# A change to a kernel

A Trainium2 kernel in Tile for eight cores. Each change is traced through the code before it is run; then its result is given, and at the end why.

## The inputs

From the reference program:

~~~python
kernel_name = 'mk_macaron_d1_jaxref_r4_767e16'
_drawn_inputs = setup_float32
def setup_float32(seed: int=0):
    np.random.seed(seed)
    _w = jnp.asarray
    def _L0_attn_setup():
        import jax, jax.numpy as jnp
        import numpy as np
        EMBED = 256
        HEADS = 16
        key = jax.random.key(0)
        ks = jax.random.split(key, 6)
        N, S = (1, 1024)
        half = EMBED // 2
        x = jax.random.normal(ks[0], (N, S, EMBED), dtype=jnp.float32)
        Wq = jax.random.normal(ks[1], (half, half), dtype=jnp.float32) * 0.02
        Wk = jax.random.normal(ks[2], (half, half), dtype=jnp.float32) * 0.02
        Wv = jax.random.normal(ks[3], (half, half), dtype=jnp.float32) * 0.02
        Wo = jax.random.normal(ks[4], (EMBED, half), dtype=jnp.float32) * 0.02
        bo = jnp.zeros((EMBED,), dtype=jnp.float32)
        return {'x': x, 'Wq': Wq, 'Wk': Wk, 'Wv': Wv, 'Wo': Wo, 'bo': bo}
    _L0_attn_in = _L0_attn_setup()
    def _L0_ffn_setup():
        import jax, jax.numpy as jnp
        import numpy as np
        B, N, D = (4, 512, 256)
        SPARSITY = 0.01
        key = jax.random.key(0)
        k1, k2, k3 = jax.random.split(key, 3)
        x = jax.random.normal(k1, (B, N, D), dtype=jnp.float32)
        spatial = jax.random.normal(k2, (D, D), dtype=jnp.float32) * 0.02
        freq = jnp.fft.fft(spatial, axis=-1)
        k = int(D * SPARSITY)
        mag = jnp.abs(freq)
        kth = jax.lax.top_k(mag, k)[0][:, -1:]
        w_sparse = jnp.where(mag >= kth, freq, 0.0 + 0j)
        bias = jax.random.normal(k3, (D,), dtype=jnp.float32) * 0.01
        return {'x': x, 'w_freq_real': jnp.real(w_sparse).astype(jnp.float32), 'w_freq_imag': jnp.imag(w_sparse).astype(jnp.float32), 'bias': bias}
    _L0_ffn_in = _L0_ffn_setup()
    _d = {'L0_attn_x': _L0_attn_in['x'], 'L0_attn_Wq': _L0_attn_in['Wq'], 'L0_attn_Wk': _L0_attn_in['Wk'], 'L0_attn_Wv': _L0_attn_in['Wv'], 'L0_attn_Wo': _L0_attn_in['Wo'], 'L0_attn_bo': _L0_attn_in['bo'], 'L0_ffn_w_freq_real': _L0_ffn_in['w_freq_real'], 'L0_ffn_w_freq_imag': _L0_ffn_in['w_freq_imag'], 'L0_ffn_bias': _L0_ffn_in['bias']}
    _x0 = _d['L0_attn_x']
    _d['L0_attn_x'] = jax.random.normal(jax.random.fold_in(jax.random.key(0), 1), (8, 512, 256), dtype=_x0.dtype)
    del _x0
    return _d
def setup_float32(seed=0):
    import zlib
    import numpy as np
    out = dict(_drawn_inputs(seed))
    spreads = {'L0_attn_bo': (0.0, 0.1)}
    factors = {'L0_attn_Wq': 8.0,
     'L0_attn_Wk': 8.0,
     'L0_attn_Wv': 8.0,
     'L0_attn_Wo': 8.0,
     'L0_ffn_bias': 6.884}
    for name, (base, spread) in spreads.items():
        noise = np.random.default_rng([zlib.crc32(name.encode()), seed]).standard_normal(out[name].shape)
        drawn = base * np.exp(spread * noise) if base else spread * noise
        out[name] = jnp.asarray(drawn.astype(out[name].dtype))
    for name, factor in factors.items():
        out[name] = (out[name] * factor).astype(out[name].dtype)
    return out
def setup_inputs():
    return {k: jnp.asarray(v).astype(jnp.bfloat16) for k, v in setup_float32(0).items()}
~~~

## The kernel

This version passes the check below.

~~~python
import numpy as np
import ml_dtypes
import concourse.bass as bass
import concourse.tile as tile
from concourse import mybir
BF = mybir.dt.bfloat16
F32 = mybir.dt.float32
ALU = mybir.AluOpType
ACTF = mybir.ActivationFunctionType
PSUM = bass.MemoryType.PSUM
S, D, HD = 512, 256, 128
EPS = 1e-5
BANK = 2048
SAFE_LO, SAFE_HI = 2.0**-90, 2.0**90
def input_shard_spec():
    return {"L0_attn_x": (("core_a", "core_b", "hbm"), None, None)}
def _dft_table():
    n = np.arange(256)
    th = 2.0 * np.pi * ((n[:128, None] * n[None, :]) % 256) / 256.0
    c, s = np.cos(th), np.sin(th)
    cz = c.copy()
    cz[0] = 0.0
    (ce, co), (se, so), (ze, zo) = ((m[:, 0::2], m[:, 1::2]) for m in (c, s, cz))
    return np.concatenate([ce, se, -ce, co, so, -co, -so, ze, zo], axis=1).astype(ml_dtypes.bfloat16)
def _small_table():
    p = np.arange(128)
    diags = [np.diag(((p % 32) // 8 == j).astype(np.float64)) for j in range(4)]
    rows = np.zeros((128, 256))
    rows[0, :] = 0.5
    rows[1, 128:] = 1.0
    first = np.zeros((128, 256))
    first[0, :] = 1.0
    return np.concatenate([np.eye(128), rows, first] + diags, axis=1).astype(ml_dtypes.bfloat16)
def kernel(tc, ins, outs):
    nc = tc.nc
    x_in, out = ins["L0_attn_x"], outs[0]
    dft = nc.inline_tensor(_dft_table(), "dft_table")
    small = nc.inline_tensor(_small_table(), "small_table")
    head_rows = nc.inline_tensor(np.repeat(np.eye(16), 8, axis=0).astype(np.float32), "head_rows")
    groups = [list(range(8))]
    ET = mybir.EngineType
    with (
        tc.sbuf_pool(name="const", bufs=1) as cp,
        tc.sbuf_pool(name="work", bufs=1) as wp,
        tc.sbuf_pool(name="ptiles", bufs=10) as pp,
        tc.sbuf_pool(name="tail", bufs=2) as tp,
        tc.sbuf_pool(name="exact", bufs=1) as xp,
        tc.tile_pool(name="psum", bufs=1, space=PSUM) as ps,
        tc.manual_schedule(engines={ET.PE, ET.Activation, ET.DVE, ET.Pool}),
    ):
        def bank(name, b, shape, dtype=F32):
            return ps.tile(shape, dtype, name=name, offset=b * BANK)
        nc.scalar.preload_act_table_set("natural_log_exp_and_others")
        cs = cp.tile([128, 9, 128], BF, name="cs")
        w = [cp.tile([128, 2, D], BF, name=f"w{i}") for i in range(2)]
        xs = [cp.tile([128, 2, D], BF, name=f"xs{h}") for h in range(2)]
        sm = cp.tile([128, 1152], BF, name="sm")
        rows = cp.tile([128, D], BF, name="rows")
        warm = cp.tile([128, 512], BF, name="warm")
        nc.vector.memset(warm[:], 0.0)
        nc.vector.memset(rows[:], 0.0)
        xv = x_in[0].rearrange("(t p) d -> p t d", p=128)
        dfv = dft.rearrange("p (b c) -> p b c", c=128)
        nc.sync.dma_start(out=w[0][:], in_=ins["L0_ffn_w_freq_real"].rearrange("(t p) o -> p t o", p=128))
        nc.scalar.dma_start(out=w[1][:], in_=ins["L0_ffn_w_freq_imag"].rearrange("(t p) o -> p t o", p=128))
        nc.sync.dma_start(out=cs[:, 0:3, :], in_=dfv[:, 0:3, :])
        nc.scalar.dma_start(out=cs[:, 3:6, :], in_=dfv[:, 3:6, :])
        nc.sync.dma_start(out=xs[0][:], in_=xv[:, 0:2, :])
        nc.scalar.dma_start(out=sm[:, 0:640], in_=small[:, 0:640])
        nc.scalar.dma_start(out=xs[1][:], in_=xv[:, 2:4, :])
        nc.sync.dma_start(out=cs[:, 6:9, :], in_=dfv[:, 6:9, :])
        nc.gpsimd.dma_start(out=rows[0:1, :], in_=ins["L0_ffn_bias"][None, :])
        nc.gpsimd.dma_start(out=rows[1:2, :], in_=ins["L0_attn_bo"][None, :])
        wqkv = cp.tile([128, 3, HD], BF, name="wqkv")
        for i, n in enumerate(["L0_attn_Wq", "L0_attn_Wk", "L0_attn_Wv"]):
            nc.gpsimd.dma_start(out=wqkv[:, i, :], in_=ins[n][:, :])
        bo_c = cp.tile([128, 2], BF, name="bo_c")
        nc.gpsimd.dma_start(out=bo_c[:], in_=ins["L0_attn_bo"].rearrange("(t p) -> p t", p=128))
        nc.sync.dma_start(out=sm[:, 640:1152], in_=small[:, 640:1152])
        wo = cp.tile([128, 2, HD], BF, name="wo")
        nc.sync.dma_start(out=wo[:], in_=ins["L0_attn_Wo"].rearrange("(t p) h -> p t h", p=128))
        bias_b = cp.tile([128, D], BF, name="bias_b")
        nc.sync.dma_start(out=bias_b[:], in_=ins["L0_ffn_bias"][None, :].to_broadcast((128, D)))
        ident = sm[:, 0:128]
        selectors = (sm[:, 128:256], sm[:, 256:384])
        first_row = sm[:, 384:640]
        diags = sm[:, 640:1152]
        eps_t = cp.tile([128, 1], F32, name="eps_t")
        nc.vector.memset(eps_t[:], EPS)
        nhalf = cp.tile([128, 2], F32, name="nhalf")
        nc.vector.memset(nhalf[:], -0.5)
        off = cp.tile([128, 128], BF, name="off")
        off_last = cp.tile([128, 64], BF, name="off_last")
        ones = cp.tile([128, 128], BF, name="ones")
        nc.vector.memset(ones[:], 1.0)
        mean = cp.tile([128, 128], BF, name="mean")
        nc.vector.memset(mean[:], 1.0 / 256)
        rowc = cp.tile([128, D], BF, name="rowc")
        nc.vector.memset(rowc[:], 0.0)
        vm = [cp.tile([128, 4, 2, HD], BF, name=f"vm{i}") for i in range(2)]
        om = cp.tile([128, 4, HD], BF, name="om")
        for i in range(2):
            nc.vector.memset(vm[i][:], 0.0)
        nc.vector.memset(om[:], 0.0)
        for j in range(4):
            nc.vector.memset(om[:, j, :].rearrange("p (c e) -> p c e", e=32)[:, :, 8 * j : 8 * j + 8], 1.0)
        hb = cp.tile([128, D], F32, name="hb")
        z1 = [wp.tile([128, D], BF, name=f"z1_{t}") for t in range(4)]
        z1t = [wp.tile([128, 2, 256], BF, name=f"z1t{h}") for h in range(2)]
        mm_w = [wp.tile([128, D], BF, name=f"mm_w{i}") for i in range(2)]
        womat = wp.tile([128, 2 * D], BF, name="womat")
        womat_c = wp.tile([128, D], BF, name="womat_c")
        means = wp.tile([128, 2], F32, name="means")
        nmean = cp.tile([128, 128], BF, name="nmean")
        nc.gpsimd.memset(nmean[:], -1.0 / 256)
        wqm = wp.tile([128, 512], BF, name="wqm")
        wkvt = wp.tile([128, 2, HD], BF, name="wkvt")
        mmc = [wp.tile([128, D], BF, name=f"mmc{i}") for i in range(2)]
        fold = [[wp.tile([128, D], BF, name=f"fold{i}{e}") for e in range(2)] for i in range(2)]
        xc = [wp.tile([128, D], BF, name=f"xc{t}") for t in range(4)]
        sq = [wp.tile([128, 2, 128], BF, name=f"sq{t}") for t in range(2)] + [wp.tile([128, 2, 256], BF, name="sq2")]
        rsb = [wp.tile([128, 128], F32, name=f"rsb{i}") for i in range(2)]
        bo_f = cp.tile([128, 2], F32, name="bo_f")
        xtb = [wp.tile([128, 2, 256], BF, name=f"xtb{h}") for h in range(2)]
        ones_f = cp.tile([128, 128], F32, name="ones_f")
        nc.gpsimd.memset(ones_f[:], 1.0)
        pks0 = wp.tile([128, 128], F32, name="pks0")
        ve2 = wp.tile([128, 2], F32, name="ve2")
        rs2 = wp.tile([128, 2], F32, name="rs2")
        diag2 = [wp.tile([128, 128], F32, name=f"diag2{n}") for n in range(2)]
        negm = wp.tile([1, 1], F32, name="negm")
        m256 = cp.tile([1, 128], F32, name="m256")
        nc.gpsimd.memset(m256[:], -256.0)
        rmf = wp.tile([128, 3], F32, name="rmf")
        rm = wp.tile([128, 2], BF, name="rm")
        xm = wp.tile([128, 4], F32, name="xm")
        junk0 = wp.tile([1, D], BF, name="junk0")
        at = [wp.tile([128, 512], BF, name=f"at{i}") for i in range(2)]
        x1ct = wp.tile([128, 2, S], BF, name="x1ct")
        z2t = [wp.tile([128, n], BF, name=f"z2t_{i}") for i, n in enumerate((128, 128, 256))]
        kt_s = [wp.tile([128, n], BF, name=f"kt_{i}") for i, n in enumerate((128, 128, 256))]
        qm = [wp.tile([128, 4, 128], BF, name=f"qm{b}") for b in range(4)]
        mv1 = [wp.tile([128, 2, 2], F32, name=f"mv1_{h}") for h in range(2)]
        rs1 = [wp.tile([128, 2], F32, name=f"rs1_{h}") for h in range(2)]
        def z2t_of(t):
            return z2t[t][:] if t < 2 else z2t[2][:, (t - 2) * 128 : (t - 1) * 128]
        def k_of(t):
            return kt_s[t][:] if t < 2 else kt_s[2][:, (t - 2) * 128 : (t - 1) * 128]
        def rstd(dst, var, on_act=True):
            if on_act:
                nc.scalar.activation(dst, var, ACTF.Ln, bias=eps_t[0 : dst.shape[0], :])
                nc.scalar.activation(dst, dst, ACTF.Exp, scale=-0.5)
            else:
                nc.gpsimd.tensor_scalar(out=dst, in0=var, scalar1=EPS, scalar2=1.0, op0=ALU.add, op1=ALU.mult)
                nc.gpsimd.tensor_tensor(out=dst, in0=dst, in1=nhalf[0 : dst.shape[0], 0 : dst.shape[1]], op=ALU.pow)
        def stats(dst, src, name):
            st = wp.tile([128, 6], F32, name=name)
            nc.vector.bn_stats(out=st[:], in_=src)
            return lambda: nc.vector.bn_aggr(out=dst, in_=st[:])
        def xhat(t):
            h, n = divmod(t, 2)
            nc.vector.tensor_scalar(
                out=z1[t][:], in0=xs[h][:, n, :], scalar1=mv1[h][:, n, 0:1], scalar2=rs1[h][:, n : n + 1],
                op0=ALU.subtract, op1=ALU.mult,
            )
        def mm(out_, lhsT, rhs, start, stop, **kw):
            nc.tensor.matmul(out_, lhsT=lhsT, rhs=rhs, start=start, stop=stop, skip_group_check=True, **kw)
        wps = bank("wps", 7, [128, 512])
        for _ in range(6):
            mm(wps[:], warm[:, 0:128], warm[:], True, True)
        for i in range(2):
            nc.vector.memset(w[i][0:1, 0, :], 0.0)
            for e, op in enumerate((ALU.add, ALU.subtract)):
                nc.vector.tensor_tensor(out=fold[i][e][:], in0=w[i][:, 0, :], in1=w[i][:, 1, :], op=op)
        nc.scalar.activation(junk0[:], rows[0:1, :], ACTF.Copy, scale=-1.0 / 256, accum_out=negm[:])
        nc.scalar.activation(rowc[0:1, :], rows[0:1, :], ACTF.Identity, bias=negm[:])
        pa = [bank(f"pa{i}", i, [128, 2, 256]) for i in range(2)]
        for e in range(2):
            for ot in range(2):
                mm(pa[ot][:, e, :], fold[0][e][:, ot * 128 : ot * 128 + 128], cs[:, 3 * e : 3 * e + 2, :], e == 0, False)
        for ot in range(2):
            for e in range(2):
                mm(
                    pa[ot][:, e, :], fold[1][e][:, ot * 128 : ot * 128 + 128], cs[:, 3 * e + 1 : 3 * e + 3, :],
                    False, True,
                )
        ph = bank("ph", 2, [128, 256])
        mm(ph[:], warm[:, 0:128], warm[:, 0:256], True, True)
        def ln1_stats(t):
            h, n = divmod(t, 2)
            return stats(mv1[h][:, n, :], xs[h][:, n, :], f"st1_{t}")
        def xcentred(t):
            h, n = divmod(t, 2)
            nc.gpsimd.tensor_scalar(
                out=xc[t][:], in0=xs[h][:, n, :], scalar1=mv1[h][:, n, 0:1], scalar2=1.0, op0=ALU.subtract, op1=ALU.mult
            )
        natural = [
            (at[ot][:].rearrange("p (c m t) -> p t c m", c=2, t=2), pa[ot][:].rearrange("p t (c m) -> p t c m", c=2))
            for ot in range(2)
        ]
        def natural_copy(eng, ot, c):
            eng(out=natural[ot][0][:, :, c], in_=natural[ot][1][:, :, c])
        for ag in [ln1_stats(0), ln1_stats(1)]:
            ag()
        natural_copy(nc.scalar.copy, 0, 1)
        natural_copy(nc.scalar.copy, 0, 0)
        rstd(rs1[0][:], mv1[0][:, :, 1])
        natural_copy(nc.vector.tensor_copy, 1, 0)
        natural_copy(nc.vector.tensor_copy, 1, 1)
        xcentred(0)
        xcentred(1)
        nc.gpsimd.tensor_copy(out=bo_f[:], in_=bo_c[:])
        xhat(0)
        xhat(1)
        def z1_transpose(h):
            for n in range(2):
                pt = bank(f"pt{h}{n}", (3, 0, 5, 4)[2 * h + n], [128, 2, 128], BF)
                for dt in range(2):
                    nc.tensor.transpose(pt[:, dt, :], z1[2 * h + n][:, dt * 128 : dt * 128 + 128], ident)
                yield z1t[h][:, :, n * 128 : n * 128 + 128], pt[:]
        xt = {}
        def xt_part(i, b, pre=(0, 1), main=True):
            tiles = [(0,), (1,), (2, 3)][i]
            h, cn = tiles[0] // 2, 128 * len(tiles)
            c0 = tiles[0] % 2 * 128
            if 0 in pre:
                xt[i] = bank(f"xt{i}", b, [128, 2, cn])
            for dt in pre:
                mm(xt[i][:, dt, :], rowc[:, dt * 128 : dt * 128 + 128], sm[:, 128 : 128 + cn], dt == 0, False)
                for m, t in enumerate(tiles):
                    mm(xt[i][:, dt, m * 128 : m * 128 + 128], xc[t][:, dt * 128 : dt * 128 + 128], ident, False, False)
            for kt in range(2 if main else 0):
                for dt in range(2):
                    mm(
                        xt[i][:, dt, :], mmc[kt][:, dt * 128 : dt * 128 + 128], z1t[h][:, kt, c0 : c0 + cn],
                        False, kt == 1,
                    )
        def transposed_weight(i, b):
            pw = bank(f"pw{i}", b, [128, HD], BF)
            nc.tensor.transpose(pw[:], wqkv[:, 1 + i, :], ident)
            return lambda: nc.vector.tensor_copy(out=wkvt[:, i, :], in_=pw[:])
        pm = [bank(f"pm{i}", 4 + i, [128, D]) for i in range(2)]
        rhs2 = {(0, 0): cs[:, 7:9, :], (0, 1): cs[:, 1:5:3, :], (1, 0): cs[:, 0:6:5, :], (1, 1): cs[:, 1:7:5, :]}
        for n, (ot, ri) in enumerate([(0, 1), (0, 0), (1, 0), (1, 1)]):
            for jt in range(2):
                lo = ri * 256 + jt * 128
                mm(pm[jt][:], at[ot][:, lo : lo + 128], rhs2[ot, ri], n == 0, n == 3)
            if n == 0:
                transposed_weight(0, 2)()
        for n, z1c in enumerate(z1_transpose(0)):
            if n == 0:
                nc.vector.tensor_copy(out=z1c[0], in_=z1c[1])
                xt_part(0, 6, main=False)
        ag1 = [ln1_stats(2)]
        nc.vector.tensor_copy(out=z1c[0], in_=z1c[1])
        ag1.append(ln1_stats(3))
        def m_evac(dst, jt, on_act):
            o_ = dst[jt][:].rearrange("p (m t) -> p t m", t=2)
            i_ = pm[jt][:].rearrange("p (t m) -> p t m", t=2)
            if on_act:
                nc.scalar.mul(out=o_, in_=i_, mul=0.5 / 256)
            else:
                nc.vector.tensor_scalar(out=o_, in0=i_, scalar1=0.5 / 256, scalar2=None, op0=ALU.mult)
        m_evac(mmc, 0, True)
        m_evac(mmc, 1, True)
        pwq = bank("pwq", 2, [128, 512])
        xt_part(0, 6, pre=())
        mm(pwq[:], wqkv[:, 0, :], diags, True, True)
        wv_copy = transposed_weight(1, 1)
        nc.scalar.activation(sq[0][:], xt[0][:], ACTF.Square)
        nc.scalar.copy(out=wqm[:], in_=pwq[:])
        for ag in ag1:
            ag()
        nc.vector.tensor_copy(out=xtb[0][:, 0, 0:128], in_=xt[0][:, 0, :])
        wv_copy()
        xt_part(1, 7, main=False)
        xt_part(1, 7, pre=())
        pvar = bank("pvar", 3, [128, 128])
        for dt in range(2):
            mm(pvar[:], mean[:], sq[0][:, dt, :], dt == 0, dt == 1)
        nc.vector.tensor_copy(out=xtb[0][:, :, 128:], in_=xt[1][:])
        nc.vector.tensor_tensor(out=sq[1][:], in0=xtb[0][:, :, 128:], in1=xtb[0][:, :, 128:], op=ALU.mult)
        rstd(rs1[1][:], mv1[1][:, :, 1], False)
        pq = [bank(f"pq0_{i}", 1 + i, [128, 2, 128]) for i in range(2)]
        pk = bank("pk0", 0, [128, 128])
        mm(pk[:], wkvt[:, 0, :], xtb[0][:, 0, 0:128], True, True)
        for i in range(2):
            for j in range(2):
                jj = 2 * i + j
                mm(pq[i][:, j, :], wqm[:, jj * 128 : jj * 128 + 128], xtb[0][:, 0, 0:128], j == 0, True)
        for jt in range(2):
            mm(pm[jt][:], at[0][:, jt * 128 : jt * 128 + 128], first_row, False, True)
        nc.scalar.activation(rsb[0][:], pvar[:], ACTF.Ln, bias=eps_t[:])
        nc.scalar.copy(out=pks0[:], in_=pk[:])
        nc.scalar.activation(rsb[0][:], rsb[0][:], ACTF.Exp, scale=-0.5)
        m_evac(mm_w, 0, True)
        pvar1 = bank("pvar1", 7, [128, 128])
        for dt in range(2):
            mm(pvar1[:], mean[:], sq[1][:, dt, :], dt == 0, dt == 1)
        nc.gpsimd.tensor_tensor(out=kt_s[0][:], in0=pks0[:], in1=rsb[0][:], op=ALU.mult)
        pk1 = bank("pk1", 4, [128, 128])
        mm(pk1[:], wkvt[:, 0, :], xtb[0][:, 0, 128:], True, True)
        for i in range(2):
            nc.vector.tensor_tensor(
                out=qm[0][:, 2 * i : 2 * i + 2, :], in0=pq[i][:],
                in1=rsb[0][:].unsqueeze(1).to_broadcast((128, 2, 128)), op=ALU.mult,
            )
        xcentred(2)
        xcentred(3)
        nc.scalar.copy(out=xtb[0][:, 1, 0:128], in_=xt[0][:, 1, :])
        nc.scalar.activation(rsb[1][:], pvar1[:], ACTF.Ln, bias=eps_t[:])
        nc.scalar.activation(rsb[1][:], rsb[1][:], ACTF.Exp, scale=-0.5)
        xhat(2)
        xhat(3)
        m_evac(mm_w, 1, False)
        nc.vector.tensor_tensor(out=kt_s[1][:], in0=pk1[:], in1=rsb[1][:], op=ALU.mult)
        for i in (1, 0):
            nc.gpsimd.tensor_tensor(
                out=z2t[i][:], in0=xtb[0][:, 0, i * 128 : i * 128 + 128], in1=rsb[i][:], op=ALU.mult
            )
        groups_av = [(b, [k], b * 128, 128) for b, k in ((0, 0), (0, 1), (1, 0), (1, 1), (0, 2), (0, 3), (1, 2), (1, 3))]
        groups_av += [(2, [k], 256, 128) for k in range(4)] + [(3, [k], 384, 128) for k in range(2)]
        groups_av += [(3, [2, 3], q0, 64) for q0 in (448, 384)]
        sizes = [2] * 5 + [3] * 16 + [2] * 3
        first_bank = [0, 2, 0, 4, 0] + [3, 0] * 8 + [4, 0, 2]
        units = [range(sum(sizes[:u]), sum(sizes[: u + 1])) for u in range(len(sizes))]
        pts = {}
        last_e = []
        def emit_last_e():
            e = ps.tile([128, 4, 512], F32, name="e_last", offset=first_bank[-2] * BANK)
            b, kts, q0, qn = groups_av[-1]
            for n, kt in enumerate(kts):
                for c in range(4):
                    rsl = slice(32 * c, 32 * c + 32)
                    mm(
                        e[:, c, n * 256 : n * 256 + 256].rearrange("p (j q) -> p j q", j=4), k_of(kt)[rsl, :],
                        qm[b][rsl, :, q0 % 128 : q0 % 128 + qn], n == 0, True,
                    )
            last_e.append(e)
        def last_exp(lo, j0, js):
            p = pp.tile([128, 3, 512], BF, name="p", tag="p")
            pv = p[:, 0:2, :].rearrange("p a b -> p (a b)")[:, 0 : 4 * js * 64].rearrange("p (c f) -> p c f", c=4)
            nc.scalar.activation(pv, last_e[0][:, :, lo : lo + js * 64], ACTF.Exp, scale=0.25)
            for c in range(4):
                for j in range(js):
                    pts[60 + c, lo // 256, j0 + j] = pv[:, c, j * 64 : j * 64 + 64]
        def emit_e(u):
            nb = sizes[u]
            e = ps.tile([128, nb, 512], F32, name=f"e{u}", offset=first_bank[u] * BANK)
            for jh in range(2 if u == 0 else 0):
                for i, sb in enumerate(units[u]):
                    rsl = slice(32 * sb, 32 * sb + 32)
                    mm(
                        e[:, i, jh * 256 : jh * 256 + 256].rearrange("p (j q) -> p j q", j=2), kt_s[0][rsl, :],
                        qm[0][rsl, 2 * jh : 2 * jh + 2, :], jh == 0, True,
                    )
            for i, sb in enumerate(units[u] if u else ()):
                b, kts, q0, qn = groups_av[sb // 4]
                rsl = slice(32 * (sb % 4), 32 * (sb % 4) + 32)
                for n, kt in enumerate(kts):
                    mm(
                        e[:, i, n * 4 * qn : (n + 1) * 4 * qn].rearrange("p (j q) -> p j q", j=4), k_of(kt)[rsl, :],
                        qm[q0 // 128][rsl, :, q0 % 128 : q0 % 128 + qn], n == 0, True,
                    )
            p = pp.tile([128, 3, 512], BF, name="p", tag="p")
            nc.scalar.activation(p[:, 0:nb, :], e[:], ACTF.Exp, scale=0.25)
            for i, sb in enumerate(units[u]):
                _, kts, _, qn = groups_av[sb // 4]
                for n in range(len(kts)):
                    for j in range(4):
                        pts[sb, n, j] = p[:, i, (n * 4 + j) * qn : (n * 4 + j + 1) * qn]
        def emit_av(g, od, pieces=(0, 1), heads=range(4), start=False):
            b, kts, q0, qn = groups_av[g]
            c0 = q0 % 128
            for n, kt in enumerate(kts):
                if n not in pieces:
                    continue
                for j in heads:
                    for kind in range(2):
                        for c in range(4):
                            csl = slice(32 * c, 32 * c + 32)
                            lhsT = vm[kt // 2][:, j, kt % 2, csl] if kind == 0 else om[:, j, csl]
                            mm(
                                od[csl, kind, c0 : c0 + qn], lhsT, pts[4 * g + c, n, j],
                                (start or b > 1 and kt == 0) and j == 0 and kind == 0, True, tile_position=(0, csl.start),
                            )
        def busy(od, n, start=False):
            for _ in range(n):
                mm(od, warm[:, 0:128], warm[:, 0:256], start, True)
        emit_e(0)
        emit_e(1)
        xt_part(2, 6, main=False)
        for o_, i_ in list(z1_transpose(1)):
            nc.vector.tensor_copy(out=o_, in_=i_)
        def values(i, b, more):
            pv_all = bank(f"pv{i}", b, [128, 262])
            pv = pv_all[:, 0:256].rearrange("p (t c) -> p t c", t=2)
            for t in range(2):
                mm(pv[:, t, :], z2t_of(2 * i + t), wkvt[:, 1, :], t == 0, True)
            rest = more(pv_all[:, 256:])
            for j in range(4):
                nc.vector.tensor_copy(
                    out=vm[i][:, j, :, :].rearrange("p t (c e) -> p (t c) e", e=32)[:, :, 8 * j : 8 * j + 8],
                    in_=pv.rearrange("p t (c e) -> p (t c) e", e=32)[:, :, 8 * j : 8 * j + 8],
                )
            rest()
        def with_bo(h):
            for dt in range(2):
                nc.gpsimd.tensor_scalar(
                    out=x1ct[:, dt, h * 256 : h * 256 + 256], in0=xtb[h][:, dt, :], scalar1=bo_f[:, dt : dt + 1],
                    scalar2=1.0, op0=ALU.add, op1=ALU.mult,
                )
        def queries(b, bk):
            pq_ = bank(f"pq{b}", bk, [128, 4, 128])
            for j in range(4):
                mm(pq_[:, j, :], wqm[:, j * 128 : j * 128 + 128], z2t_of(b), j == 0, True)
            nc.vector.tensor_copy(out=qm[b][:], in_=pq_[:])
        queries(1, 7)
        emit_e(2)
        emit_e(3)
        xt_part(2, 6, pre=())
        nc.vector.tensor_copy(out=xtb[1][:], in_=xt[2][:])
        nc.vector.tensor_tensor(out=sq[2][:], in0=xtb[1][:], in1=xtb[1][:], op=ALU.mult)
        pwm = bank("pwm", 7, [128, 2 * D])
        for et in range(2):
            mm(pwm[:, et * 128 : et * 128 + 128], wo[:, et, :], ident, et == 0, True)
        for et in range(2):
            mm(pwm[:, D:], wo[:, et, :], mm_w[et][:], False, et == 1)
        emit_e(4)
        pkv = bank("pkv", 6, [128, 512])
        mm(pkv[:, 258:], warm[:, 0:128], warm[:, 0:254], True, True)
        pks = wp.tile([128, 256], F32, name="pks")
        mm(pkv[:, 0:256], wkvt[:, 0, :], xtb[1][:, 0, :], False, True)
        def second_half_3():
            pv = pkv[:, 256:258]
            for n in range(2):
                for dt in range(2):
                    mm(pv[:, n : n + 1], sq[2][:, dt, n * 128 : n * 128 + 128], mean[:, 0:1], False, dt == 1)
            nc.vector.tensor_scalar(out=ve2[:], in0=pv, scalar1=EPS, scalar2=None, op0=ALU.add)
            nc.gpsimd.tensor_tensor(out=rs2[:], in0=ve2[:], in1=nhalf[:], op=ALU.pow)
        def diagonals():
            for n in range(2):
                nc.vector.tensor_scalar(
                    out=diag2[n][:], in0=ident, scalar1=rs2[:, n : n + 1], scalar2=None, op0=ALU.mult
                )
        def second_half_4():
            prs = bank("prs", 7, [128, 256])
            for n in range(2):
                mm(prs[:, n * 128 : n * 128 + 128], ones_f[:], diag2[n][:], n == 0, True)
            for n in range(2):
                c = slice(n * 128, n * 128 + 128)
                nc.vector.tensor_tensor(out=kt_s[2][:, c], in0=pks[:, c], in1=prs[:, c], op=ALU.mult)
            nc.vector.tensor_tensor(out=z2t[2][:], in0=xtb[1][:, 0, :], in1=prs[:], op=ALU.mult)
        def norm(b, od, c0=0, qn=128, final=False):
            src_d, src_o = od[:, 1, c0 : c0 + qn], od[:, 0, c0 : c0 + qn]
            if not final:
                ods = tp.tile([128, 2, qn], F32, name="ods", tag=f"ods{qn}")
                nc.vector.tensor_copy(out=ods[:], in_=od[:, :, c0 : c0 + qn])
                src_d, src_o = ods[:, 1, :], ods[:, 0, :]
            rd = tp.tile([128, qn], F32, name="rd", tag=f"rd{qn}")
            nc.vector.reciprocal(out=rd[:], in_=src_d)
            att = tp.tile([128, qn], BF, name="att", tag=f"att{qn}")
            nc.vector.tensor_mul(out=att[:], in0=src_o, in1=rd[:])
            clamped = tp.tile([128, qn], F32, name="clamped", tag=f"clamped{qn}")
            nc.gpsimd.tensor_scalar(
                out=clamped[:], in0=rd[:], scalar1=SAFE_LO, scalar2=SAFE_HI, op0=ALU.max, op1=ALU.min
            )
            to = off_last[:] if final else off[:, 0:qn] if b == 0 else clamped[:]
            nc.gpsimd.tensor_tensor(out=to, in0=rd[:], in1=clamped[:], op=ALU.subtract)
            if b > 0 and not final:
                nc.gpsimd.tensor_tensor(out=off[:, 0:qn], in0=off[:, 0:qn], in1=clamped[:], op=ALU.add)
            return att
        pxs = {}
        def x1_rows(t, px, q0=0, qn=128, **kw):
            lo = t * 128 + q0
            for dt in range(2):
                mm(px[0][:, dt * 128 : dt * 128 + 128], x1ct[:, dt, lo : lo + qn], ident, dt == 0, False, **kw)
                mm(px[1], x1ct[:, dt, lo : lo + qn], mm_w[dt][:], False, False, **kw)
        last = 3
        def new_px(i, bk):
            both = bank(f"px{i}", bk, [128, 2, D])
            pxs[i] = [both[:, n, :] for n in range(2)]
            if i < last:
                x1_rows(i, pxs[i])
            else:
                lo = 64 * (4 - i)
                pxs[i] = [p[lo : lo + 64] for p in pxs[i]]
                x1_rows(last, pxs[i], lo, 64, **place(lo))
        def tail_tiles(i):
            return [tp.tile([128, n], F32, name=f"{k}3", tag=f"{k}3") for k, n in (("st", 6), ("mv", 2), ("rs", 1), ("x2h", D))]
        def finish_a(i, att):
            for n in range(2):
                mm(pxs[i][n], att[:], womat[:, n * D : (n + 1) * D], False, True)
            st3, mv3, rs3, x2h = tail_tiles(i)
            nc.vector.bn_stats(out=st3[:], in_=pxs[i][0])
            nc.vector.bn_aggr(out=mv3[:], in_=st3[:])
            rstd(rs3[:], mv3[:, 1:2], False)
            nc.vector.scalar_tensor_tensor(
                out=x2h[:], in0=pxs[i][0], scalar=xm[:, i : i + 1], in1=hb[:], op0=ALU.add, op1=ALU.add
            )
            return i, slice(0, 128), pxs[i][1], rs3, x2h
        def new_var(i, bk):
            lo = 64 * (4 - i)
            pxs[i].append(bank(f"pc{i}", bk, [128, D])[lo : lo + 64])
            for dt in range(2):
                lhsT = x1ct[:, dt, last * 128 + lo : last * 128 + lo + 64]
                mm(pxs[i][2][:, dt * 128 : dt * 128 + 128], lhsT, ident, dt == 0, False, **place(lo))
        def finish_half(i, att):
            lo = 64 * (4 - i)
            r = slice(lo, lo + 64)
            px0, px1, pc = pxs[i]
            for dst, rhs in ((pc, womat_c[:]), (px0, womat[:, 0:D]), (px1, womat[:, D:])):
                mm(dst, att[:], rhs, False, True, **place(lo))
            junk, ssum, rs3, x2h = (
                tp.tile([128, n], F32, name=f"h{k}", tag=f"h{k}") for k, n in (("jk", D), ("ss", 1), ("rs", 1), ("x2", D))
            )
            nc.scalar.activation(junk[r], pc, ACTF.Square, bias=means[r, 1:2], accum_out=ssum[r])
            nc.scalar.activation(rs3[r], ssum[r], ACTF.Ln, scale=1.0 / D, bias=eps_t[r])
            nc.scalar.activation(rs3[r], rs3[r], ACTF.Exp, scale=-0.5)
            def residual():
                nc.vector.scalar_tensor_tensor(
                    out=x2h[r], in0=px0, scalar=xm[r, last : last + 1], in1=hb[r], op0=ALU.add, op1=ALU.add
                )
                return i, r, px1, rs3, x2h
            return residual
        def place(lo):
            return {"tile_position": (0, lo)} if lo else {}
        evs = [wp.tile([128, 8, D + 2 * (i == 4)], BF, name=f"ev{i}") for i in range(5)]
        obs = [wp.tile([128, D + 2 * (i == 4)], BF, name=f"ob{i}") for i in range(5)]
        def send(i, rows_):
            ev, ob = evs[i], obs[i]
            step = 32 if i > 1 else 128
            for n, lo in enumerate(range(rows_.start, rows_.stop, step)):
                r = slice(lo, lo + step)
                sem = cc.sems[(0, 1, 2, 6, 8)[i] + n]
                inc = cc.remote_dma_broadcast_einops(ev[r], ob[r], remote_sem=sem, repeat="R p f -> S p R f")
                cc.wait_inc(sem, inc, acquire=[ev[r]])
                queue = nc.sync
                q0 = min(i, last) * 128 + lo
                queue.dma_start(out=out[:, q0 : q0 + step, :].rearrange("r p d -> p r d"), in_=ev[r, :, 0:D])
        def core_flag():
            pf = bank("pf", 3, [128, 192])
            junk = wp.tile([128, 192], BF, name="junk")
            mm(pf[:, 0:128], ones[:], off[:], True, True)
            mm(pf[:, 128:192], ones[:], off_last[:], False, True)
            nc.scalar.activation(junk[0:64], pf[0:64], ACTF.Identity, accum_out=obs[4][0:64, D : D + 2].bitcast(F32))
        def finish_b(i, r, px1, rs3, x2h):
            if i == 4:
                core_flag()
            nc.vector.scalar_tensor_tensor(
                out=obs[i][r, 0:D], in0=px1, scalar=rs3[r], in1=x2h[r], op0=ALU.mult, op1=ALU.add
            )
            send(i, r)
        def exchange(src, dst, repeat):
            with tc.collective(replica_groups=groups, shared_outs=[dst[:]], sems=1) as cc:
                (recv,) = cc.sems
                inc = cc.remote_dma_broadcast_einops(dst[:], src[:], remote_sem=recv, repeat=repeat)
                cc.wait_inc(recv, inc, acquire=[dst[:]])
        def exact():
            hm = xp.tile([128, 16], F32, name="hm")
            xob = xp.tile([128, 4, D], BF, name="xob")
            xev = xp.tile([128, 8, 4, D], BF, name="xev")
            nc.sync.dma_start(out=hm[:], in_=head_rows[:, :])
            qa = xp.tile([128, 4, 128], BF, name="qa")
            ka = xp.tile([128, S], BF, name="ka")
            vx = xp.tile([128, 4, HD], BF, name="vx")
            acc = xp.tile([128, 4, 128], F32, name="acc")
            qh = xp.tile([128, 4, 128], BF, name="qh")
            for i, (k0, kn) in enumerate(((0, 128), (128, 128), (256, 256))):
                nc.scalar.copy(out=ka[:, k0 : k0 + kn], in_=kt_s[i][:])
            nc.gpsimd.memset(acc[:], 0.0)
            for i in range(2):
                vi = vx[:, 2 * i : 2 * i + 2, :]
                nc.gpsimd.tensor_tensor(out=vi, in0=vm[i][:, 0, :, :], in1=vm[i][:, 1, :, :], op=ALU.add)
                for j in (2, 3):
                    nc.gpsimd.tensor_tensor(out=vi, in0=vi, in1=vm[i][:, j, :, :], op=ALU.add)
            for b in range(4):
                nc.gpsimd.tensor_tensor(out=qa[:, b, :], in0=qm[b][:, 0, :], in1=qm[b][:, 1, :], op=ALU.add)
                for j in (2, 3):
                    nc.gpsimd.tensor_tensor(out=qa[:, b, :], in0=qa[:, b, :], in1=qm[b][:, j, :], op=ALU.add)
            with tc.For_i(0, 16) as h:
                rows_h = hm[:, bass.ds(h, 1)]
                nc.vector.tensor_scalar(out=qh[:], in0=qa[:], scalar1=rows_h, scalar2=None, op0=ALU.mult)
                for b in range(4):
                    e = bank(f"xe{b}", b % 2, [128, S])
                    mm(e[:], qh[:, b, :], ka[:], True, True)
                    top = xp.tile([128, 1], F32, name=f"top{b}")
                    den = xp.tile([128, 1], F32, name=f"den{b}")
                    pe = xp.tile([128, S], F32, name=f"pe{b}")
                    pn = xp.tile([128, S], BF, name=f"pn{b}")
                    pnt = xp.tile([128, 4, 128], BF, name=f"pnt{b}")
                    nc.vector.tensor_reduce(out=top[:], in_=e[:], op=ALU.max, axis=mybir.AxisListType.X)
                    nc.vector.tensor_scalar(out=top[:], in0=top[:], scalar1=-0.25, scalar2=None, op0=ALU.mult)
                    nc.scalar.activation(pe[:], e[:], ACTF.Exp, bias=top[:], scale=0.25, accum_out=den[:])
                    nc.vector.reciprocal(out=den[:], in_=den[:])
                    nc.vector.tensor_scalar(out=pn[:], in0=pe[:], scalar1=den[:], scalar2=None, op0=ALU.mult)
                    pt_ = bank(f"xt{b}", 2 + b % 2, [128, 4, 128], BF)
                    for kt in range(4):
                        nc.tensor.transpose(pt_[:, kt, :], pn[:, kt * 128 : kt * 128 + 128], ident)
                    nc.vector.tensor_copy(out=pnt[:], in_=pt_[:])
                    po = bank(f"xo{b}", 4 + b % 2, [128, 128])
                    for kt in range(4):
                        mm(po[:], vx[:, kt, :], pnt[:, kt, :], kt == 0, kt == 3)
                    nc.vector.scalar_tensor_tensor(
                        out=acc[:, b, :], in0=po[:], scalar=rows_h, in1=acc[:, b, :], op0=ALU.mult, op1=ALU.add
                    )
            for b in range(4):
                att = xp.tile([128, 128], BF, name=f"xatt{b}")
                nc.vector.tensor_copy(out=att[:], in_=acc[:, b, :])
                px = bank(f"xpx{b}", 7, [128, 2, D])
                x1_rows(b, [px[:, i, :] for i in range(2)])
                for i in range(2):
                    mm(px[:, i, :], att[:], womat[:, i * D : (i + 1) * D], False, True)
                st = xp.tile([128, 6], F32, name=f"xst{b}")
                mv = xp.tile([128, 2], F32, name=f"xmv{b}")
                rs = xp.tile([128, 1], F32, name=f"xrs{b}")
                x2h = xp.tile([128, D], F32, name=f"xx2h{b}")
                nc.vector.bn_stats(out=st[:], in_=px[:, 0, :])
                nc.vector.bn_aggr(out=mv[:], in_=st[:])
                rstd(rs[:], mv[:, 1:2])
                nc.vector.scalar_tensor_tensor(
                    out=x2h[:], in0=px[:, 0, :], scalar=xm[:, b : b + 1], in1=hb[:], op0=ALU.add, op1=ALU.add
                )
                nc.vector.scalar_tensor_tensor(
                    out=xob[:, b, :], in0=px[:, 1, :], scalar=rs[:], in1=x2h[:], op0=ALU.mult, op1=ALU.add
                )
            exchange(xob, xev, "R p b f -> S p R b f")
            for b in range(4):
                nc.sync.dma_start(
                    out=out[:, b * 128 : b * 128 + 128, :].rearrange("r p d -> p r d"), in_=xev[:, :, b, :]
                )
        def half_of_bias():
            nc.gpsimd.tensor_scalar(out=hb[:], in0=bias_b[:], scalar1=0.5, scalar2=0.0, op0=ALU.mult, op1=ALU.add)
        def matrix_means(pv):
            for dt in range(2):
                mm(pv[:, dt : dt + 1], at[0][:, dt * 128 : dt * 128 + 128], first_row[:, 0:1], False, True)
            mm(pv[:, 2:3], m256[:], negm[:], False, True)
            def evac():
                nc.vector.tensor_scalar(out=rmf[:], in0=pv[:, 0:3], scalar1=0.5 / 256, scalar2=None, op0=ALU.mult)
                nc.gpsimd.tensor_copy(out=rm[:], in_=rmf[:, 0:2])
            return evac
        def row_means(pv):
            for t in range(4):
                h, n = divmod(t, 2)
                for dt in range(2):
                    mm(pv[:, t : t + 1], z1t[h][:, dt, n * 128 : n * 128 + 128], rm[:, dt : dt + 1], False, dt == 1)
            for et in range(2):
                mm(pv[:, 4:5], wo[:, et, :], mean[:, 0:1], False, et == 1)
                mm(pv[:, 5:6], nmean[:], bo_c[:, et : et + 1], False, et == 1)
            def evac():
                nc.vector.tensor_copy(out=means[:], in_=pv[:, 4:6])
                for h in range(2):
                    nc.vector.scalar_tensor_tensor(
                        out=xm[:, 2 * h : 2 * h + 2], in0=pv[:, 2 * h : 2 * h + 2], scalar=rmf[:, 2:3],
                        in1=mv1[h][:, :, 0], op0=ALU.add, op1=ALU.add,
                    )
            return evac
        for _ in range(2):
            mm(pkv[:, 258:], warm[:, 0:128], warm[:, 0:254], False, True)
        second_half_3()
        nc.vector.tensor_copy(out=pks[:], in_=pkv[:, 0:256])
        nc.vector.tensor_copy(out=womat[:], in_=pwm[:])
        def centred_rows():
            nmw = wp.tile([128, 1], F32, name="nmw")
            nc.gpsimd.tensor_scalar(
                out=nmw[:], in0=means[:, 0:1], scalar1=-1.0, scalar2=0.0, op0=ALU.mult, op1=ALU.add
            )
            nc.gpsimd.tensor_scalar(
                out=womat_c[:], in0=womat[:, 0:D], scalar1=nmw[:], scalar2=1.0, op0=ALU.add, op1=ALU.mult
            )
        od01 = bank("od01", 6, [128, 2, 2, 128])
        diagonals()
        emit_e(5)
        values(0, 6, matrix_means)
        emit_e(6)
        second_half_4()
        with tc.collective(replica_groups=groups, shared_outs=[ev[:] for ev in evs], sems=10) as cc:
            emit_e(7)
            emit_av(0, od01[:, 0], start=True)
            half_of_bias()
            emit_e(8)
            emit_av(1, od01[:, 0])
            with_bo(0)
            emit_e(9)
            emit_av(2, od01[:, 1])
            values(1, 7, row_means)
            emit_e(10)
            with_bo(1)
            emit_av(3, od01[:, 1])
            queries(2, 7)
            emit_e(11)
            emit_av(4, od01[:, 0])
            queries(3, 7)
            emit_e(12)
            emit_av(5, od01[:, 0])
            centred_rows()
            att0 = norm(0, od01[:, 0])
            emit_e(13)
            emit_av(6, od01[:, 1])
            new_px(0, 7)
            emit_e(14)
            half = finish_a(0, att0)
            emit_av(7, od01[:, 1])
            att1 = norm(1, od01[:, 1])
            finish_b(*half)
            emit_e(15)
            od2 = bank("od2", 6, [128, 2, 128])
            emit_e(16)
            emit_av(8, od2)
            emit_av(9, od2)
            emit_e(17)
            new_px(1, 7)
            half = finish_a(1, att1)
            emit_e(18)
            emit_av(10, od2)
            emit_e(19)
            finish_b(*half)
            emit_av(11, od2)
            att2 = norm(2, od2)
            new_px(2, 7)
            emit_e(20)
            od3 = bank("od3", 6, [128, 2, 128])
            emit_av(12, od3)
            emit_e(21)
            half = finish_a(2, att2)
            emit_last_e()
            last_exp(0, 0, 4)
            last_exp(256, 0, 2)
            last_exp(384, 2, 2)
            emit_av(13, od3)
            finish_b(*half)
            emit_av(14, od3)
            att3 = norm(3, od3, 64, 64)
            new_px(3, 4)
            new_px(4, 5)
            emit_av(15, od3, (0,))
            emit_av(15, od3, (1,), (0, 1))
            new_var(3, 7)
            emit_av(15, od3, (1,), (2, 3))
            half3 = finish_half(3, att3)
            new_var(4, 2)
            att4 = norm(3, od3, 0, 64, True)
            half3 = half3()
            half4 = finish_half(4, att4)
            finish_b(*half3)
            finish_b(*half4())
        flag = wp.tile([1, 1], F32, name="flag")
        nc.vector.tensor_reduce(
            out=flag[:], in_=evs[4][0:1, :, D : D + 2].bitcast(F32), op=ALU.add, axis=mybir.AxisListType.XY
        )
        unsafe = nc.values_load(
            flag[:].bitcast(mybir.dt.int32), skip_runtime_bounds_check_because="only compared with zero"
        )
        with tc.If(unsafe != 0, preferred_fallthrough_block=False):
            exact()
~~~

## The check

Each version is built for the chip and then run in the instruction-level simulator with its race detector on. The run must end, and the outputs must be finite and agree with the reference within bounds. A version can fail by a data race, a semaphore race, a deadlock, NaN or inf, wrong values, a read of memory that it has not written, or a refusal by the build. The simulator fills memory that was never written with NaN and refuses most reads of bytes that still belong to an earlier tile. Tile gives a tile its slot at its first write; tiles of one tag take their slots in the order in which the code first writes them, while other ready work may be reordered; a deadlock over slots is found when the kernel is built. The race detector takes semaphore waits and drains, with what follows from them, as order. Queue order serves between TensorE's matmuls and transposes, except in the row-tile case below; on another engine it does not order a compute instruction's write after an earlier compute instruction's read, whatever the distance. It also counts as data races, when nothing orders them, two engines on one PSUM bank and 32-partition quadrant, reads included; two matmuls from different row tiles of one tiling mode into one bank and quadrant; and two Pool instructions in which different Q7 cores both read or both write the same 16 partitions, the cores being counted from each operand's start partition. A wait on an engine's compute instruction covers its earlier compute instructions. Most reads of SBUF or PSUM bytes last written under another tensor's name are refused, padding included.

## Change 1, to the kernel above

~~~diff
--- before.py
+++ after.py
@@ -125,6 +125,8 @@
         ones_f = cp.tile([128, 128], F32, name="ones_f")
         nc.gpsimd.memset(ones_f[:], 1.0)
         pks0 = wp.tile([128, 128], F32, name="pks0")
+        pqs = wp.tile([128, 2, 128], BF, name="pqs")
+        rsb0 = wp.tile([128, 128], BF, name="rsb0")
         ve2 = wp.tile([128, 2], F32, name="ve2")
         rs2 = wp.tile([128, 2], F32, name="rs2")
         diag2 = [wp.tile([128, 128], F32, name=f"diag2{n}") for n in range(2)]
@@ -292,31 +294,32 @@
             mm(pm[jt][:], at[0][:, jt * 128 : jt * 128 + 128], first_row, False, True)
         nc.scalar.activation(rsb[0][:], pvar[:], ACTF.Ln, bias=eps_t[:])
         nc.scalar.copy(out=pks0[:], in_=pk[:])
-        nc.scalar.activation(rsb[0][:], rsb[0][:], ACTF.Exp, scale=-0.5)
-        m_evac(mm_w, 0, True)
-        pvar1 = bank("pvar1", 7, [128, 128])
+        nc.scalar.activation(rsb0[:], rsb[0][:], ACTF.Exp, scale=-0.5)
+        nc.scalar.copy(out=pqs[:], in_=pq[1][:])
+        pvar1 = bank("pvar1", 7, [128, 2, 128])
+        pk1 = pvar1[:, 1, :]
         for dt in range(2):
-            mm(pvar1[:], mean[:], sq[1][:, dt, :], dt == 0, dt == 1)
-        nc.gpsimd.tensor_tensor(out=kt_s[0][:], in0=pks0[:], in1=rsb[0][:], op=ALU.mult)
-        pk1 = bank("pk1", 4, [128, 128])
-        mm(pk1[:], wkvt[:, 0, :], xtb[0][:, 0, 128:], True, True)
-        for i in range(2):
+            mm(pvar1[:, 0, :], mean[:], sq[1][:, dt, :], dt == 0, dt == 1)
+        mm(pk1, wkvt[:, 0, :], xtb[0][:, 0, 128:], False, True)
+        nc.gpsimd.tensor_tensor(out=kt_s[0][:], in0=pks0[:], in1=rsb0[:], op=ALU.mult)
+        for i, src in enumerate((pq[0], pqs)):
             nc.vector.tensor_tensor(
-                out=qm[0][:, 2 * i : 2 * i + 2, :], in0=pq[i][:],
-                in1=rsb[0][:].unsqueeze(1).to_broadcast((128, 2, 128)), op=ALU.mult,
+                out=qm[0][:, 2 * i : 2 * i + 2, :], in0=src[:],
+                in1=rsb0[:].unsqueeze(1).to_broadcast((128, 2, 128)), op=ALU.mult,
             )
         xcentred(2)
         xcentred(3)
         nc.scalar.copy(out=xtb[0][:, 1, 0:128], in_=xt[0][:, 1, :])
-        nc.scalar.activation(rsb[1][:], pvar1[:], ACTF.Ln, bias=eps_t[:])
+        nc.scalar.activation(rsb[1][:], pvar1[:, 0, :], ACTF.Ln, bias=eps_t[:])
         nc.scalar.activation(rsb[1][:], rsb[1][:], ACTF.Exp, scale=-0.5)
         xhat(2)
         xhat(3)
+        nc.vector.tensor_tensor(out=kt_s[1][:], in0=pk1, in1=rsb[1][:], op=ALU.mult)
         m_evac(mm_w, 1, False)
-        nc.vector.tensor_tensor(out=kt_s[1][:], in0=pk1[:], in1=rsb[1][:], op=ALU.mult)
+        m_evac(mm_w, 0, False)
         for i in (1, 0):
             nc.gpsimd.tensor_tensor(
-                out=z2t[i][:], in0=xtb[0][:, 0, i * 128 : i * 128 + 128], in1=rsb[i][:], op=ALU.mult
+                out=z2t[i][:], in0=xtb[0][:, 0, i * 128 : i * 128 + 128], in1=(rsb0, rsb[1])[i][:], op=ALU.mult
             )
         groups_av = [(b, [k], b * 128, 128) for b, k in ((0, 0), (0, 1), (1, 0), (1, 1), (0, 2), (0, 3), (1, 2), (1, 3))]
         groups_av += [(2, [k], 256, 128) for k in range(4)] + [(3, [k], 384, 128) for k in range(2)]
~~~

### Trace

1. The diff, hunk by hunk.
 - Hunk 1 adds two tiles in `wp` (bufs=1): `pqs`, [128,2,128] BF, and `rsb0`, [128,128] BF, created with `name="rsb0"`.
 - Hunk 2, on ACT: the Exp for block 0 now writes `rsb0` instead of `rsb[0]`; `m_evac(mm_w, 0, True)` becomes a copy of `pq[1]` into `pqs`.
 - Hunk 2, on PSUM: `pvar1` in bank 7 grows to [128,2,128], and `pk1` becomes its second half instead of a tile in bank 4.
 - Hunk 2, on the readers: `kt_s[0]`, `qm[0]` and `z2t[0]` take `rsb0`; `kt_s[1]` moves ahead of `m_evac(mm_w, 1, False)`, and `m_evac(mm_w, 0, False)` follows on DVE.

2. Bank 7 accumulation. `mm(pvar1[:, 0, :], ..., dt == 0, dt == 1)` has start at dt=0, which clears the bits of the whole 2 KiB bank in all four quadrants, as the Trainium skill's PSUM page states. dt=1 adds on columns 0..127. `mm(pk1, ..., False, True)` then meets columns 128..255 with clear bits and overwrites. No start follows between them. The tile is 1024 bytes per partition, inside the bank. The values of `pk1` are right.

3. Does sharing bank 7 make two engines collide? PE writes both halves. ACT's Ln reads half 0, and DVE reads half 1 for `kt_s[1]`. That DVE read also takes `rsb[1]`, which ACT's Exp writes after the Ln, so the two reads are ordered by data. PE against ACT is a same-tensor, same-bank pair, which Tile serializes. The earlier tenant `xt[1]` has its last read in the copy to `xtb[0][:, :, 128:]`, from which `sq[1]`, the input of these matmuls, derives. The next tenant is `pq1` of `queries(1, 7)`, after `kt_s[1]` in the code. That bank closes.

4. Banks 4 and 5. `pm[0]` (bank 4) now lives until the DVE `m_evac(mm_w, 0, False)`. The next writer of bank 4 is `pt11` in `z1_transpose(1)`, and of bank 5 `pt10`; both come after the evacuations in code order, and `emit_e(3)` at banks 4..5 later still. `mm_w[0]` is first read at `pwm`, after `emit_e(3)`. Its DVE form is the one that already serves jt=1. No hazard.

5. Banks 1 and 2. `pq[1]` in bank 2 is read only by the ACT copy, `pq[0]` in bank 1 only by DVE. `emit_e(0)` takes banks 0..1 and `emit_e(1)` banks 2..3, both later in the code. `pqs` is written entirely, 256 columns, before `qm[0][:, 2:4, :]` reads it.

6. Operands. GpSimd multiplies `pks0` (F32, SBUF) by `rsb0` (BF, SBUF); no PSUM operand. DVE multiplies `pq[0]` (PSUM) by a broadcast of `rsb0`, so one PSUM input; then `pqs` by `rsb0`, both SBUF from partition 0, so one quadrant. `(rsb0, rsb[1])[i][:]` gives `rsb[1]` for i=1 and `rsb0` for i=0. All legal.

7. Precision. `rsb0` in BF costs up to about 0.2 to 0.4 percent on block 0's scale, and `pqs` one more rounding of q. The results `kt_s[0]`, `qm[0]`, `z2t[0]` were BF already. The added error has the size of roundings already present, so a wrong value looks unlikely.

8. Who owns the bytes of the new tiles? `pqs` is a fresh name. For `rsb0`, the list above it reads `rsb = [wp.tile([128, 128], F32, name=f"rsb{i}") for i in range(2)]`, whose names are "rsb0" and "rsb1". The new tile is `wp.tile([128, 128], BF, name="rsb0")`: same pool, same name, no `tag`. Are they one tag? Tiles of one tag share the pool's `bufs` slots here, sized to the largest, and an untagged tile without `offset=` takes its name as tag. The code agrees that the key is the name rather than the Python variable: lists such as `xs` and `fold` sit in bufs=1 pools with all members live together, kept apart only by the number in the name, and tiles meant to rotate carry an explicit tag, like `tag=f"rd{qn}"`. The duplicated PSUM name "xt0" in `exact()` is no counterexample, since those tiles have explicit offsets. So tag "rsb0" in `wp` has one slot of 512 bytes per partition and two tiles.

9. Walk the slot. The first write of tag "rsb0" is `nc.scalar.activation(rsb[0][:], pvar[:], ACTF.Ln, ...)`; the F32 tile takes the only slot. The second tile's first write is `nc.scalar.activation(rsb0[:], rsb[0][:], ACTF.Exp, scale=-0.5)`, and it needs a slot. The slot is freed by the release of `rsb[0]`, which depends on every accessor of `rsb[0]`. Those accessors are the Ln and this very Exp, which reads it. The Exp therefore waits for a release that waits for the Exp. In the earlier version the Exp wrote in place and no second tile existed.

10. Could reordering escape this? The cycle has one instruction in it, so no order of the others helps, and ACT is under manual schedule besides. The remaining tag users, `rsb[1]` and `pqs`, are alone on their tags.

11. Weighing. Steps 2 to 7 find no race, stale read or illegal operand. Step 9 finds a slot cycle that is certain on every schedule and met while the build allocates slots. The only softness is how the builder treats a repeated name; a refusal for the duplicate would be the alternative. The forecast is a deadlock over the "rsb0" slot, found at build.

Verdict before the run: it deadlocks (chance of passing: 8 in 100).

### Result

The version deadlocked.

~~~text
concourse.bass_interp.DeadlockException: Deadlock detected!
Tile rsb0_206 (needed by I-353, InstActivation from kernel.py::297) is waiting for a slot of tag 'rsb0' (without tag= or offset=, a tile's tag is its name) of pool 'work' (bufs=1); all of that tag's slots are held by rsb0_197.
If the tiles on a line above must be live at the same time, raise bufs= for their tag or give some of them another tag.
Core 0, ins I-354, InstTensorCopy from kernel.py::298 deadlocked waiting for instruction I-353, InstActivation from kernel.py::297 to start in instruction I-354
Core 0, ins I-359, InstTensorTensor from kernel.py::304 deadlocked waiting for instruction I-353, InstActivation from kernel.py::297 to complete in instruction I-359
Core 0, ins I-360, InstTensorTensor from kernel.py::306 deadlocked waiting for instruction I-353, InstActivation from kernel.py::297 to complete in instruction I-360
Core 0, ins I-361, InstTensorTensor from kernel.py::306 deadlocked waiting for instruction I-354, InstTensorCopy from kernel.py::298 to complete in instruction I-361
Core 0, ins I-361, InstTensorTensor from kernel.py::306 deadlocked waiting for instruction I-353, InstActivation from kernel.py::297 to complete in instruction I-361
Core 0, ins I-361, InstTensorTensor from kernel.py::306 deadlocked waiting for instruction I-360, InstTensorTensor from kernel.py::306 to start in instruction I-361
Core 0, ins I-362, InstTensorScalarPtr from kernel.py::196 deadlocked waiting for instruction I-359, InstTensorTensor from kernel.py::304 to start in instruction I-362
Core 0, ins I-363, InstTensorScalarPtr from kernel.py::196 deadlocked waiting for instruction I-362, InstTensorScalarPtr from kernel.py::196 to start in instruction I-363
Core 0, ins I-364, InstTensorCopy from kernel.py::312 deadlocked waiting for instruction I-354, InstTensorCopy from kernel.py::298 to start in instruction I-364
Core 0, ins I-365, InstActivation from kernel.py::313 deadlo
~~~

## Trying a fix

Step 9 found this fault: rsb0_206 is the new BF tile, needed by I-353, the Exp at line 297; rsb0_197 is the F32 `rsb[0]`, which that Exp reads. Both are untagged, named "rsb0", in `work` with bufs=1. A distinct name gives the BF tile its own slot.

~~~diff
--- before.py
+++ after.py
@@ -127,5 +127,5 @@
         pks0 = wp.tile([128, 128], F32, name="pks0")
         pqs = wp.tile([128, 2, 128], BF, name="pqs")
-        rsb0 = wp.tile([128, 128], BF, name="rsb0")
+        rsb0 = wp.tile([128, 128], BF, name="rsb0_bf")
         ve2 = wp.tile([128, 2], F32, name="ve2")
         rs2 = wp.tile([128, 2], F32, name="rs2")
~~~

The tag "rsb0_bf" has one tile and one slot, so the Exp can write it while `rsb[0]` is live. It adds 256 bytes per partition to `work`, and `pqs` 512. What the deadlock may have hidden is the rest of the change: bank 7 shared by `pvar1` and `pk1`, banks 4 and 5 held longer, and the bf16 rounding of the scale. Steps 2 to 5 hold on the banks, so the remaining doubt is space and accuracy. Chance of passing: 86 in 100.

The patched version passed the check.

The run confirms that a separate name cures the deadlock and that the whole of change 1, with the new name, passes the check; the patched version was not run on a chip. The patch gives up nothing of the change, adds no order, and costs 256 bytes per partition. The bank 7, `pqs` and bf16 hunks passed together, and no run tested any of them alone. No other printed place needs the same mending.

## Why change 1 failed

The rule that decides is in the message: without `tag=` or `offset=`, a tile's tag is its name, so two tiles of one name in a bufs=1 pool share one slot. An instruction that first writes the second while reading the first waits for itself.

In the kernel before the change the Exp wrote `rsb[0]` in place, so the tag had one tile.

On a chip. The build stops while the instructions are being ordered, so no program exists and nothing reaches a chip.

The trace in hindsight. The forecast was right, and by the true cause. Steps 8 and 9 decided it, and both hold: the name "rsb0" matched against the `rsb` list, then the one slot walked to the Exp.

The message settles the doubt left in step 11 about a repeated name: the builder does not refuse it but treats it as a shared tag. The patched version keeps the bank 7, `pqs` and mixed-precision edits unchanged, so the closings of steps 2 to 7 agree with its pass.

To carry over. When a change adds an untagged tile to a bufs=1 pool, compare its name with every name already formed there, f-string lists included. If one matches, check whether the old tile is still used by the first write of the new one, or by anything that must come after that write.
